# Double-buffered edge loads, one load per turn for edges and owner rows, and a new home for the window bases

A Trainium2 kernel in raw Bass, reviewed for correctness before it was run.

## The reference

~~~python
import numpy as np
import jax
import jax.numpy as jnp
def _softmax(x, axis=-1):
    return jax.nn.softmax(x, axis=axis)
def _gelu(x):
    return jax.nn.gelu(x, approximate=True)
def _silu(x):
    return jax.nn.silu(x)
def _sigmoid(x):
    return jax.nn.sigmoid(x)
def _layernorm(x, axis=-1, eps=1e-05):
    m = jnp.mean(x, axis=axis, keepdims=True)
    v = jnp.var(x, axis=axis, keepdims=True)
    return (x - m) / jnp.sqrt(v + eps)
def _scatter_add(tgt, idx, src, axis=0):
    return tgt.at[idx].add(src)
def _segment_sum(src, seg, n):
    return jax.ops.segment_sum(src, seg, n)
kernel_name = 'mk_gnn_preln_d2_gnn_r8_92948c'
def setup_inputs(seed: int=0):
    np.random.seed(seed)
    _w = jnp.asarray
    def _rec_inputs():
        import jax
        import jax.numpy as jnp
        _gk = jax.random.key(seed)
        x = -0.0009044 + 1 * jax.random.normal(jax.random.fold_in(_gk, 1), (12500, 32), jnp.float32)
        src = jax.random.randint(jax.random.fold_in(_gk, 2), (400000,), 0, 12500, jnp.int32)
        dst = jnp.minimum((12500 * jax.random.uniform(jax.random.fold_in(_gk, 3), (400000,)) ** 2.0).astype(jnp.int32), 99999)
        _o = jnp.argsort(dst, stable=True)
        src = src[_o]
        dst = dst[_o]
        edge_attr_16 = 0.000196303 + 1.00016 * jax.random.normal(jax.random.fold_in(_gk, 12), (400000, 16), jnp.float32)
        edge_attr_32 = -9.77346e-05 + 0.999888 * jax.random.normal(jax.random.fold_in(_gk, 13), (400000, 32), jnp.float32)
        return (x, src, dst, edge_attr_16, edge_attr_32)
    x, src, dst, edge_attr_16, edge_attr_32 = _rec_inputs()
    def _L0_gnn_setup():
        import jax, jax.numpy as jnp
        import numpy as np
        N = 6250
        E = 200000
        DN = 32
        DE = 16
        DI = DN + DE
        DH = 2 * DI
        def _linear_params(key, fan_in, fan_out, dtype=jnp.float32):
            k1, k2 = jax.random.split(key)
            bound = 1.0 / np.sqrt(fan_in)
            w = jax.random.uniform(k1, (fan_in, fan_out), dtype, -bound, bound)
            b = jax.random.uniform(k2, (fan_out,), dtype, -bound, bound)
            return (w, b)
        key = jax.random.key(seed)
        ks = jax.random.split(key, 7)
        x = jax.random.normal(ks[0], (N, DN), dtype=jnp.float32)
        edge_index = jax.random.randint(ks[1], (2, E), 0, N, dtype=jnp.int64)
        edge_attr = jax.random.normal(ks[2], (E, DE), dtype=jnp.float32)
        w1a, b1a = _linear_params(ks[3], DI, DH)
        w1b, b1b = _linear_params(ks[4], DH, DH)
        w2a, b2a = _linear_params(ks[5], DN + DH, DI)
        w2b, b2b = _linear_params(ks[6], DI, DN)
        return {'x': x, 'edge_index': edge_index, 'edge_attr': edge_attr, 'w1a': w1a, 'b1a': b1a, 'w1b': w1b, 'b1b': b1b, 'w2a': w2a, 'b2a': b2a, 'w2b': w2b, 'b2b': b2b}
    _L0_gnn_all = _L0_gnn_setup()
    _L0_gnn_in = {k: v for k, v in _L0_gnn_all.items() if k in ('w1a', 'b1a', 'w1b', 'b1b', 'w2a', 'b2a', 'w2b', 'b2b')}
    del _L0_gnn_all
    def _L1_gnn_setup():
        import jax, jax.numpy as jnp
        import numpy as np
        N_NODES = 6250
        N_EDGES = 200000
        D_FEAT = 32
        key = jax.random.key(seed)
        k1, k2, k3, k4 = jax.random.split(key, 4)
        node_feat = jax.random.normal(k1, (N_NODES, D_FEAT), dtype=jnp.float32)
        edge_feat = jax.random.normal(k2, (N_EDGES, D_FEAT), dtype=jnp.float32)
        eps = jnp.zeros((1,), dtype=jnp.float32)
        src = jax.random.randint(k3, (N_EDGES,), 0, N_NODES, dtype=jnp.int64)
        dst = jax.random.randint(k4, (N_EDGES,), 0, N_NODES, dtype=jnp.int64)
        return {'node_feat': node_feat, 'edge_feat': edge_feat, 'eps': eps, 'src': src, 'dst': dst}
    _L1_gnn_all = _L1_gnn_setup()
    _L1_gnn_in = {k: v for k, v in _L1_gnn_all.items() if k in ('eps',)}
    del _L1_gnn_all
    return {'x': x, 'src': src, 'dst': dst, 'edge_attr_16': edge_attr_16, 'edge_attr_32': edge_attr_32, 'L0_gnn_w1a': _L0_gnn_in['w1a'], 'L0_gnn_b1a': _L0_gnn_in['b1a'], 'L0_gnn_w1b': _L0_gnn_in['w1b'], 'L0_gnn_b1b': _L0_gnn_in['b1b'], 'L0_gnn_w2a': _L0_gnn_in['w2a'], 'L0_gnn_b2a': _L0_gnn_in['b2a'], 'L0_gnn_w2b': _L0_gnn_in['w2b'], 'L0_gnn_b2b': _L0_gnn_in['b2b'], 'L1_gnn_eps': _L1_gnn_in['eps']}
def reference(x, src, dst, edge_attr_16, edge_attr_32, L0_gnn_w1a, L0_gnn_b1a, L0_gnn_w1b, L0_gnn_b1b, L0_gnn_w2a, L0_gnn_b2a, L0_gnn_w2b, L0_gnn_b2b, L1_gnn_eps):
    import jax
    import jax.numpy as jnp
    def _L0_gnn_ref(x, edge_index, edge_attr, w1a, b1a, w1b, b1b, w2a, b2a, w2b, b2b):
        import jax, jax.numpy as jnp
        import numpy as np
        N = 6250
        E = 200000
        DN = 32
        DE = 16
        DI = DN + DE
        DH = 2 * DI
        def _linear_params(key, fan_in, fan_out, dtype=jnp.float32):
            k1, k2 = jax.random.split(key)
            bound = 1.0 / np.sqrt(fan_in)
            w = jax.random.uniform(k1, (fan_in, fan_out), dtype, -bound, bound)
            b = jax.random.uniform(k2, (fan_out,), dtype, -bound, bound)
            return (w, b)
        row = edge_index[0]
        col = edge_index[1]
        h = jnp.concatenate([x[row], edge_attr], axis=1)
        h = jnp.maximum(h @ w1a + b1a, 0.0)
        h = h @ w1b + b1b
        s = jax.ops.segment_sum(h, col, num_segments=x.shape[0])
        cnt = jax.ops.segment_sum(jnp.ones((col.shape[0],), x.dtype), col, num_segments=x.shape[0])
        agg = s / jnp.maximum(cnt, 1.0)[:, None]
        h2 = jnp.concatenate([x, agg], axis=1)
        h2 = jnp.maximum(h2 @ w2a + b2a, 0.0)
        return h2 @ w2b + b2b
    def _L1_gnn_ref(node_feat, edge_feat, eps, src, dst):
        import jax, jax.numpy as jnp
        import numpy as np
        N_NODES = 6250
        N_EDGES = 200000
        D_FEAT = 32
        m = jax.nn.relu(node_feat[src] + edge_feat)
        neigh = jax.ops.segment_sum(m, dst, num_segments=node_feat.shape[0])
        return (1.0 + eps[0]) * node_feat + neigh
    edge_index = jnp.stack([src, dst])
    h = jnp.maximum(_layernorm(x, axis=-1), 0.0)
    x = x + _L0_gnn_ref(h, edge_index, edge_attr_16, L0_gnn_w1a, L0_gnn_b1a, L0_gnn_w1b, L0_gnn_b1b, L0_gnn_w2a, L0_gnn_b2a, L0_gnn_w2b, L0_gnn_b2b)
    h = jnp.maximum(_layernorm(x, axis=-1), 0.0)
    x = x + _L1_gnn_ref(h, edge_attr_32, L1_gnn_eps, src, dst)
    return x
_drawn_inputs = setup_inputs
def setup_inputs(seed=0):
    import zlib
    import numpy as np
    out = dict(_drawn_inputs(seed))
    spreads = {}
    factors = {'edge_attr_16': 8.0,
     'L0_gnn_w1a': 8.0,
     'L0_gnn_b1a': 33.149,
     'L0_gnn_w1b': 6.31,
     'L0_gnn_b1b': 51.679,
     'L0_gnn_b2a': 30.821,
     'L0_gnn_b2b': 7.765}
    for name, (base, spread) in spreads.items():
        noise = np.random.default_rng([zlib.crc32(name.encode()), seed]).standard_normal(out[name].shape)
        drawn = base * np.exp(spread * noise) if base else spread * noise
        out[name] = jnp.asarray(drawn.astype(out[name].dtype))
    for name, factor in factors.items():
        out[name] = (out[name] * factor).astype(out[name].dtype)
    return out
~~~

## The kernel before

This version passed the check below.

Parts that the change does not touch are left out, as marked.

~~~python
from collections import namedtuple
from contextlib import ExitStack
import concourse.bass as bass
from concourse import mybir
P = 128
WINDOW = 48
WINDOW_SHARE_BITS = 16
WINDOW_SHARE = -(-(1 << WINDOW_SHARE_BITS) // WINDOW)
TILES = 5
CHUNK = TILES * P
SLOTS = 5
ROW_PAD = SLOTS
PIECE_BITS = 4
PICK_SLOTS = (0, 1, 2, 3, 4)
LN_EPS = 1e-5
F32 = mybir.dt.float32
F32R = mybir.dt.float32r
I32 = mybir.dt.int32
ALU = mybir.AluOpType
ACT = mybir.ActivationFunctionType
AX = mybir.AxisListType
Pick = namedtuple("Pick", "slot tile row place")
PICK_TABLE = (Pick(0, 4, 1, 0), Pick(1, 4, 2, 1), Pick(1, 3, 0, 5), Pick(2, 4, 3, 2), Pick(3, 4, 4, 3),
              Pick(3, 3, 5, 6), Pick(4, 4, 6, 4))
PICK_ROWS = len(PICK_TABLE)
LAYER_PICKS = ((tuple(pick for pick in PICK_TABLE if pick.tile == TILES - 1),) * 2,
               (PICK_TABLE, PICK_TABLE))
BATCH_SLOTS = ((0, 1), (2, 3), (4,))
BATCH_OF_SLOT = (0, 0, 1, 1, 2)
Turn = namedtuple("Turn", "half offset")
def number(turn):
    return 2 * turn.half + turn.offset
def odd(turn):
    return turn.offset % 2
def step_on(turn, steps):
    return Turn(turn.half, turn.offset + steps)
def before(turn, even_count, odd_count):
# ... lines 38 to 48 left out
def gnn_kernel(nc, x, src_cols, src_picks, dst_cols, dst_rows, edge16, edge32, w1a, b1a, w1b_t, b1b,
               w2a, b2a, w2b, b2b, eps, out):
    N, D = x.shape
    EDGE_ROWS = edge16.shape[1]
    D_EDGE = EDGE_ROWS // TILES
    PICK_ROW = P - D
    CHUNKS = edge16.shape[0]
    H1 = b1a.shape[0]
    H2 = b2a.shape[0]
    NP = 125
    BLOCKS = N // NP
    ITERS = CHUNKS // SLOTS
    SUMS = H1 + 1
    H2C = H2 + 1
    R_PAD = 64
    PSUM_COLS = 512
    LN_BLOCKS = 20
    LN_STEPS = BLOCKS // LN_BLOCKS
    GROUP = P // D
    GROUPS = BLOCKS // GROUP
    STEP_GROUPS = LN_BLOCKS // GROUP
    ROW_SLOTS = 4
    BATCH = 4
    BATCHES = BLOCKS // BATCH
    PAIRS = BATCH // 2
    AHEAD = 3
    PIECE = 1 << PIECE_BITS
    PIECES = -(-BLOCKS // PIECE)
    HIGH_BITS = 12
    OUT_BATCH = 10
    OUT_BATCHES = BLOCKS // OUT_BATCH
    LATE_ENDS = (20, 40, 60, 80, 92, 100)
    PLACES = ITERS * PICK_ROWS
    SUM_COLS = max(N + 2 * WINDOW, P * BLOCKS)
    TURN_SIDE = 32
    SIDES = P // TURN_SIDE
    VECTOR_BATCHES = 4
    TENSOR_BATCHES = OUT_BATCHES - VECTOR_BATCHES
    WIDES = 3
    SPLIT_ROWS = (slice(0, 112), slice(112, NP))
# ... lines 89 to 95 left out
    projected_rows = nc.dram_tensor("projected_rows", [N, H1], F32, kind="Internal").ap()
    hidden_rows = nc.dram_tensor("hidden_rows", [N, D], F32, kind="Internal").ap()
    base_rows = nc.dram_tensor("base_rows", [ITERS, ROW_PAD], I32, kind="Internal").ap()
    base_line = nc.dram_tensor("base_line", [ITERS, SLOTS], F32, kind="Internal").ap()
    owner_rows = nc.dram_tensor("owner_rows", [ITERS, PICK_ROWS, P], F32, kind="Internal").ap()
    far_rows = nc.dram_tensor("far_rows", [ITERS, ROW_PAD], I32, kind="Internal").ap()
    with ExitStack() as ctx:
        def sb(name, shape, dt=F32, scope=None):
            return (scope or ctx).enter_context(nc.sbuf_tensor(name, shape, dt))
        def sem(name):
            return ctx.enter_context(nc.semaphore(name))
# ... lines 107 to 129 left out
        sources = sb("sources", [P, CHUNKS, TILES], I32)
        destinations = sb("destinations", [P, CHUNKS, TILES], I32)
        offsets = destinations[:, :, :].bitcast(F32)
        places = sb("places", [P, ITERS, PICK_ROWS])
        low = sb("low", [P, SLOTS])
        high = sb("high", [P, SLOTS])
        low_i = sb("low_i", [P, ROW_PAD], I32)
        far_i = sb("far_i", [P, ROW_PAD], I32)
        far_n = sb("far_n", [P, ROW_PAD], I32)
        base_all = sb("base_all", [P, CHUNKS])
        bases = sb("bases", [1, ITERS * ROW_PAD], I32)
        fars = sb("fars", [1, ITERS * ROW_PAD], I32)
        far_max = sb("far_max", [1, 1])
        far_flag = sb("far_flag", [1, 1], I32)
        far_offset = sb("far_offset", [P, TILES])
        index = [sb(f"index{k}", [P, TILES], I32) for k in range(SLOTS)]
        edge_r = [sb(f"edge_r{k}", [P, TILES, D]) for k in range(SLOTS)]
        edge_t = [edge_r[k][:, :, :].rearrange("p t d -> p (t d)")[:, 0:P] for k in range(SLOTS)]
        gathered = [sb(f"gathered{k}", [P, TILES, H1]) for k in range(SLOTS)]
        messages = sb("messages", [P, SLOTS * TILES, SUMS])
        message = [messages[:, k * TILES:(k + 1) * TILES, :] for k in range(SLOTS)]
        owner_in = sb("owner_in", [P, PICK_ROWS, P])
        wide_rows = [sb(f"wide_rows{s}", [P, P]) for s in range(WIDES)]
        bank = [ctx.enter_context(nc.psum_tensor(f"bank{k}", [P, PSUM_COLS], F32)) for k in range(8)]
# ... lines 154 to 161 left out
        N_MEAN_WEIGHTS = 3
        N_LATE_WEIGHTS = 6
        far_staged = sem("far_staged")
        far_edge_in = sem("far_edge_in")
        far_multiplied = sem("far_multiplied")
        far_added = sem("far_added")
        far_moved = sem("far_moved")
        far_hot = sem("far_hot")
        far_window = sem("far_window")
        owners_out = sem("owners_out")
        owners_in = [[sem(f"owners_in{layer}_{b}") for b in range(len(BATCH_SLOTS))] for layer in range(2)]
        x_view = x.rearrange("(p b) f -> p b f", b=BLOCKS)
        out_view = out.rearrange("(p b) f -> p b f", b=BLOCKS)
        projected_view = projected_rows.rearrange("(p b) f -> p b f", b=BLOCKS)
        hidden_view = hidden_rows.rearrange("(p b) f -> p b f", b=BLOCKS)
        SCRATCH_EDGES = CHUNKS * TILES
        SCRATCH_ROWS = SCRATCH_EDGES + SLOTS * CHUNK
        SCRATCH = SCRATCH_ROWS + 5 * PLACES
# ... lines 180 to 188 left out
        FIRST_CODES = 4
        def move_rows(engine, to, of, done):
            for rows in SPLIT_ROWS:
                engine.dma_start(to(rows), of(rows)).then_inc(done, 16)
        ROWS_MOVED = 16 * len(SPLIT_ROWS)
        def rows_of_batch(picks, b):
            rows = [pick.row for pick in picks if pick.slot in BATCH_SLOTS[b]]
            return slice(min(rows), max(rows) + 1)
        def load_owners(layer, b, i):
            rows = rows_of_batch(LAYER_PICKS[layer][1], b)
            nc.sync.dma_start(owner_in[:, rows, :],
                              owner_rows[bass.ds(i, 1), rows, :].rearrange("o r e -> (o r) e").partition_broadcast(P)
                              ).then_inc(owners_in[layer][b], 16)
        def ln_blocks(step):
            return slice(step * LN_BLOCKS, (step + 1) * LN_BLOCKS)
        def norm_semaphores(layer):
            return {name: sem(f"{name}{layer}") for name in
                    ("totals", "averaged", "centred", "squared", "spreads", "rooted", "inverted", "normed")}
        def split_semaphores(layer):
# ... lines 208 to 255 left out
        def keep_high(act, masked, step, p):
            act.wait_ge(p["masked"], step + 1)
            nc.scalar.copy(part_high[0:NP, ln_blocks(step), :], masked[0:NP, :, :]).then_inc(p["high_copied"], 1)
        def gathered_rows(k, row):
            flat = gathered[k][:, :, :].rearrange("p t n -> p (t n)")[:, 0:TILES * row]
# ... lines 261 to 264 left out
        def groups_of(step):
            return range(step * STEP_GROUPS, (step + 1) * STEP_GROUPS)
        def borrowed_steps(flat, s):
            return flat[:, s * LN_BLOCKS * D:(s + 1) * LN_BLOCKS * D].rearrange("p (b f) -> p b f", f=D)
        def prepare(scope):
# ... lines 270 to 300 left out
            N_DIAGONALS = 2 * GROUP
            N_EDGE_WEIGHTS = TILES + 2
            LEAD = 2
            CODE_STEP = LN_STEPS - 2
            TURN_CODES_AFTER = GROUPS - 3
# ... lines 306 to 308 left out
            def moved(g):
                count = sum(by_scalar(h) == by_scalar(g) for h in range(g + 1))
                return (moved_by_scalar if by_scalar(g) else moved_by_vector), count
            def copy_projected(copy, on, g, done):
                on.wait_ge(products, g + 1)
                if g >= ROW_SLOTS:
                    on.wait_ge(rows_out[g % ROW_SLOTS], ROWS_MOVED * (g // ROW_SLOTS))
                copy(projected[0:NP, g % ROW_SLOTS, :, :],
                     bank[2 + g % 2][0:NP, 0:GROUP * H1].rearrange("p (j n) -> p j n", n=H1)).then_inc(done, 1)
            with nc.Block() as block:
                @block.sync
                def _(sp):
# ... lines 321 to 329 left out
                    for step in range(LEAD + 1, LN_STEPS):
                        load_nodes(step)
                    sp.dma_start(w1b_ext_t[0:H1, 0:H1], w1b_t).then_inc(mean_weights_in, 16)
                    sp.dma_start(w1b_ext_t[0:H1, H1:SUMS], b1b.unsqueeze(1)).then_inc(mean_weights_in, 16)
                    sp.dma_start(w2a_low[0:H1, :], w2a[D:D + H1, :]).then_inc(mean_weights_in, 16)
                    sp.dma_start(sources[:, :, :], src_cols).then_inc(sources_in, 16)
                    for g in range(GROUPS):
# ... lines 337 to 350 left out
                def _(act):
                    def copy_turned(g):
                        act.wait_ge(turned, g + 1)
                        if g >= 2:
                            act.wait_ge(self_products, g - 1)
                        nc.scalar.copy(hidden_t[:, g % 2, 0:NP], bank[g % 2][:, 0:NP]).then_inc(turned_copied, 1)
                    def copy_self(g):
                        act.wait_ge(self_products, g + 1)
# ... lines 359 to 365 left out
                    act.dma_start(w_edge[EDGE_ROWS:EDGE_ROWS + 1, :, :], spread(b1a.unsqueeze(0), TILES, 1)
                                  ).then_inc(edge_weights_in, 16)
                    act.dma_start(w_edge[PICK_ROW:P, TILES - 1, :], w1a[0:D, :]).then_inc(edge_weights_in, 16)
                    act.wait_ge(ln_eps_ready, 1)
                    for step in range(LEAD):
# ... lines 371 to 401 left out
                def _(pool):
# ... lines 403 to 418 left out
                    pool.wait_ge(fills, 1 + WIDES)
                    nc.gpsimd.memset(w_mean[H1:SUMS, H2:H2C], 1.0).then_inc(tail_fills, 1)
                    pool.wait_ge(tail_fills, 1)
                    nc.gpsimd.memset(sums[:, SCRATCH:SUM_COLS], 0.0).then_inc(tail_fills, 1)
                    for k in range(SLOTS):
                        nc.gpsimd.memset(message[k][:, :, H1:SUMS], 1.0).then_inc(tail_fills, 1)
                    pool.wait_ge(tail_fills, 2 + SLOTS)
                    for step in range(LN_STEPS):
# ... lines 427 to 467 left out
                def _(dve):
# ... lines 469 to 497 left out
                    def place():
                        nc.vector.scalar_tensor_tensor(out=places[:, :, :].rearrange("p i r -> p (i r)"),
                                                       in0=picked_source, scalar=float(-PIECE), in1=block_of,
                                                       op0=ALU.mult, op1=ALU.add).then_inc(places_ready, 1)
                    nc.vector.memset(ln_eps[:, :], LN_EPS).then_inc(ln_eps_ready, 1)
                    nc.vector.memset(zero_col[:, :], 0.0)
                    for k in range(SLOTS):
                        nc.vector.memset(edge_t[k][64:PICK_ROW, :], 1.0)
                    dve.wait_ge(counted, 2)
                    nc.vector.tensor_copy(window_f[:, :], window_i[:, :])
                    nc.vector.tensor_scalar(minus_piece[:, :], piece_i[:, :], -1.0, None, ALU.mult)
                    for step in range(LEAD):
                        dve.wait_ge(x_in[step], ROWS_MOVED)
                        centre(dve, step, norm)
# ... lines 512 to 514 left out
                    for step in range(LN_STEPS):
                        ahead = step + LEAD
                        for n, g in enumerate(groups_of(step)):
# ... lines 518 to 534 left out
                            if step == CODE_STEP + 1 and n == 2:
                                place()
                            if not by_scalar(g):
                                copy_projected(nc.vector.tensor_copy, dve, g, moved_by_vector)
                    dve.wait_ge(places_ready, 1)
                    copy_first_indices()
                    dve.wait_ge(codes_turned, 2)
                    nc.vector.memset(sums[:, SCRATCH_ROWS:SCRATCH], 0.0)
        def sum_near_windows(layer, scope):
            width, row, table = (SUMS, H1, projected_rows) if layer == 0 else (D, D, hidden_rows)
            edge_in = [sem(f"edge_in{layer}_{k}") for k in range(SLOTS)]
            gather_in = gathers_in[layer]
            multiplied = sem("multiplied") if layer == 0 else None
            added = sem(f"added{layer}")
            indexed = sem(f"indexed{layer}")
            rectified = sem(f"rectified{layer}")
            hot = sem(f"hot{layer}")
# ... lines 552 to 554 left out
            PICKS = [len(some) for some in picks]
            ROUND = sum(PICKS)
            NBATCHES = len(BATCH_SLOTS)
# ... lines 558 to 574 left out
            if layer:
# ... lines 576 to 578 left out
                turned_aside = sem("turned_aside")
                aside = slice(TENSOR_BATCHES * OUT_BATCH, BLOCKS)
                turned_sums = sb("turned_sums", [P, BLOCKS - TENSOR_BATCHES * OUT_BATCH, D], scope=scope)
            owner_hot = sb(f"owner_hot{layer}", [P, PIECES * PICKS[1] * P], F32R, scope=scope)
            hot_cols, placed_cols = SLOTS * TILES * WINDOW, 2 * PIECE * D
            if layer == 0:
                flat = hidden[:, :, :].rearrange("p b f -> p (b f)")[:, 0:hot_cols + placed_cols]
                onehots = flat[:, 0:hot_cols].rearrange("p (k t w) -> p k t w", k=SLOTS, w=WINDOW)
                onehot = [onehots[:, k, :, :] for k in range(SLOTS)]
                placed_flat = flat[:, hot_cols:hot_cols + placed_cols]
            else:
                onehot = [message[k][:, :, D:D + WINDOW] for k in range(SLOTS)]
                placed_flat = sb("placed", [P, placed_cols], scope=scope)[:, :]
            placed_halves = placed_flat.rearrange("p (s b f) -> p s b f", s=2, f=D)
            placed_rows = [placed_halves[:, half, :, :] for half in range(2)]
            places_flat = places[:, :, :].rearrange("p i r -> p (i r)")
            def batch_hot(b, parity):
                first = PIECES * P * sum(pick.slot < BATCH_SLOTS[b][0] for pick in picks[1])
                rows = rows_of_batch(picks[parity], b)
                return owner_hot[0:NP, first:first + PIECES * P * (rows.stop - rows.start)]
            def pick_hot(pick, j, parity):
                b = BATCH_OF_SLOT[pick.slot]
                hots = batch_hot(b, parity).rearrange("p (j s e) -> p j s e", j=PIECES, e=P)
                return hots[:, j, pick.row - rows_of_batch(picks[parity], b).start, :]
            if layer == 0:
                LOOK, SELECT = 3, 3
# ... lines 605 to 607 left out
            else:
                LOOK, SELECT = 2, 1
# ... lines 610 to 615 left out
            GEN_STEP = (0, 1, 3) if layer == 0 else (0, 2, 4)
            piece_order = [0, PIECES - 1, *range(1, PIECES - 1)]
            products_of_a_pick = [(j, part) for j in piece_order for part in (part_high, part_low)]
            def picks_of(k, turn):
                return [n for n, pick in enumerate(picks[odd(turn)]) if pick.slot == k]
            def tiles_in(k, parity):
                return TILES - sum(pick.slot == k for pick in picks[parity])
            def picks_before(turn):
# ... lines 624 to 634 left out
            FIRST, BEFORE_LAST, LAST = Turn(0, 0), Turn(0, ITERS - 2), Turn(0, ITERS - 1)
            HALVES = (ITERS - 1) // 2
            with nc.Block(no_gpsimd_drain=True) as block:
                @block.sync
                def _(sp):
                    def exchange_bounds():
# ... lines 641 to 644 left out
                        sp.wait_ge(bounds_out, 48)
                        sp.dma_start(base_all[:, :], base_line.rearrange("i s -> (i s)").partition_broadcast(P)
                                     ).then_inc(bounds_in, 16)
                        sp.dma_start(bases[:, :], base_rows.rearrange("i s -> (i s)").unsqueeze(0)
                                     ).then_inc(bounds_in, 16)
                        sp.dma_start(fars[:, :], far_rows.rearrange("i s -> (i s)").unsqueeze(0)
                                     ).then_inc(bounds_in, 16)
                    def load_first_edges(k):
                        if layer == 0:
                            sp.dma_start(edge_t[k][0:EDGE_ROWS, :],
                                         edge16[k, :, :]).then_inc(edge_in[k], 16)
                        else:
                            sp.dma_start(edge_r[k][:, :, :], edge32[k, :, :, :]).then_inc(edge_in[k], 16)
                    load_first_edges(0)
                    if layer == 0:
                        sp.wait_ge(owners_out, ROWS_MOVED)
                        for b in range(NBATCHES):
                            load_owners(layer, b, 0)
                    for k in range(1, SLOTS):
                        load_first_edges(k)
                    if layer == 0:
                        sp.dma_start(destinations[:, :, :], dst_cols).then_inc(destinations_in, 16)
                        exchange_bounds()
                        sp.dma_start(eps_col[:, :], eps.partition_broadcast(P)).then_inc(late_weights_in, 16)
                        sp.dma_start(bias_self[:, :], b2a.partition_broadcast(P)).then_inc(late_weights_in, 16)
                        for j in range(2):
                            sp.dma_start(w_out[j * R_PAD:j * R_PAD + H2, j, :], w2b).then_inc(late_weights_in, 16)
                            sp.dma_start(w_out[j * R_PAD + H2:j * R_PAD + H2C, j, :],
                                         b2b.unsqueeze(0)).then_inc(late_weights_in, 16)
                    with sp.Fori(0, ITERS - 1) as i:
                        for b in range(NBATCHES):
                            sp.wait_ge(owners_hot[b], i + 1)
                            load_owners(layer, b, i + 1)
                    if layer:
                        for q in range(TENSOR_BATCHES):
                            sp.wait_ge(joined, q + 1)
                            move_rows(sp, lambda rows: out_view[rows, out_blocks(q), :],
                                      lambda rows: nodes[rows, out_blocks(q), :], stored)
                        sp.wait_ge(stored, ROWS_MOVED * (TENSOR_BATCHES + 1))
                @block.gpsimd
# ... lines 685 to 704 left out
                def _(pe):
                    def sum_pieces(n, turn):
                        pick, home = picks[odd(turn)][n], place_in_round(n, turn)
                        pe.wait_ge(owners_hot[BATCH_OF_SLOT[pick.slot]], number(turn) + 1)
                        pe.wait_ge(pieces_placed, picks_before(turn) + (n + ROUND + 1 - since(pick_home, home)))
                        for m, (j, part) in enumerate(products_of_a_pick):
# ... lines 711 to 716 left out
                    def turn_pick(n, turn):
                        pe.wait_ge(picked, picks_before(turn) + (n + ROUND + 1))
                        pe.wait_ge(picks_copied, picks_before(turn) + (n + ROUND))
                        nc.tensor.transpose(bank[7][:, 0:P], wide_rows[wide_home[place_in_round(n, turn)]][:, :],
                                            ident[:, :]).then_inc(picks_turned, 1)
                    def edge_products(k, turn):
                        i = number(turn)
                        pe.wait_ge(edge_in[k], 16 * i + 16)
                        pe.wait_ge(picks_copied, picks_before(turn) + (picks_of(k, turn)[0] + ROUND + 1))
                        pe.wait_ge(rectified, SLOTS * i + (k + SLOTS + 1 - since(edge_home, k)))
                        nc.tensor.matmul(bank[edge_home[k]][:, 0:TILES * H1], edge_t[k][:, :],
                                         w_edge[:, :, :].rearrange("p t n -> p (t n)"),
                                         start=True, stop=True).then_inc(multiplied, 1)
                    def scatter(k, turn):
                        i = number(turn)
                        pe.wait_ge(rectified, SLOTS * i + (k + SLOTS + 1))
                        pe.wait_ge(hot, SLOTS * i + (k + 1))
                        pe.wait_ge(summed, SLOTS * i + (k + SLOTS + 1 - len(window_banks)))
                        for t in range(TILES):
                            last = nc.tensor.matmul(bank[window_home(k, turn)][0:width, 0:WINDOW],
# ... lines 737 to 755 left out
                    pe.sem_inc(windows, SLOTS)
                    pe.wait_ge(ramps_ready, (layer + 1) * len(ramp))
                    pe.sem_inc(pieces_summed, ROUND)
                    if layer == 0:
# ... lines 760 to 780 left out
                    if layer:
                        pe.wait_ge(summed, SLOTS * ITERS + SLOTS)
                        for q in range(TENSOR_BATCHES):
                            for j in range(OUT_BATCH):
                                last = nc.tensor.transpose(bank[q][0:NP, j * D:(j + 1) * D],
                                                           sums[0:D, q * OUT_BATCH + j:N:BLOCKS], ident[0:D, 0:D])
                            last.then_inc(turned, 1)
                @block.scalar
                def _(act):
                    def make_hots(b, turn):
                        i, past = number(turn), step_on(turn, -1)
                        used = [n for k in BATCH_SLOTS[b] for n in picks_of(k, past)]
                        act.wait_ge(owners_in[layer][b], 16 * i + 16)
                        act.wait_ge(pieces_summed, picks_before(past) + (ROUND + used[-1] + 1))
                        whole_batch = batch_hot(b, odd(turn))
                        hots = whole_batch.rearrange("p (j e) -> p j e", j=PIECES)
                        rows = owner_in[0:NP, rows_of_batch(picks[odd(turn)], b), :].rearrange("p r e -> p (r e)")
                        for j in range(PIECES):
                            last = nc.scalar.activation(hots[:, j, :], rows, ACT.Square,
                                                        bias=minus_piece[0:NP, j:j + 1], scale=1.0)
                        last.then_inc(squares_up, 1)
                        act.wait_ge(squares_up, NBATCHES * i + (b + 1))
                        nc.scalar.activation(whole_batch, whole_batch.bitcast(F32), ACT.Relu, bias=1.0,
                                             scale=-1.0).then_inc(owners_hot[b], 1)
                    def copy_pick(n, turn):
                        act.wait_ge(picks_turned, picks_before(turn) + (n + ROUND + 1))
                        slot = picks[odd(turn)][n].slot
                        act.wait_ge(multiplied, SLOTS * number(turn) + (slot + 1))
                        nc.scalar.copy(edge_t[slot][PICK_ROW:P, :], bank[7][PICK_ROW:P, 0:P]).then_inc(picks_copied, 1)
                    def rectify(k, turn):
                        i = number(turn)
                        act.wait_ge(windows, SLOTS * i + (k + 1))
                        act.wait_ge(added, SLOTS * i + (k + SLOTS + 1))
                        tiles = TILES
                        if layer == 0:
                            tiles = tiles_in(k, odd(turn))
                            act.wait_ge(multiplied, SLOTS * i + (k + SLOTS + 1))
                            nc.scalar.activation(message[k][:, TILES - 1, 0:row],
                                                 bank[edge_home[k]][:, (TILES - 1) * H1:TILES * H1], ACT.Relu)
                        nc.scalar.activation(message[k][:, 0:tiles, 0:row], gathered_rows(k, row)[:, 0:tiles, :],
                                             ACT.Relu).then_inc(rectified, 1)
                    def load_edges(k, i):
                        if layer == 0:
                            act.dma_start(edge_t[k][0:EDGE_ROWS, :],
                                          edge16[bass.ds(SLOTS * i + k, 1), :, :].rearrange("o d e -> (o d) e")
                                          ).then_inc(edge_in[k], 16)
                        else:
                            act.dma_start(edge_r[k][:, :, :],
                                          edge32[bass.ds(SLOTS * i + k, 1), :, :, :].rearrange("o p t d -> (o p) t d")
                                          ).then_inc(edge_in[k], 16)
                    def chunks(turn, last=False):
                        for k in range(SLOTS):
                            rectify(k, turn)
                            if not last:
                                load_edges(k, number(turn) + 1)
                            if layer == 0 and not (last and k + 2 >= SLOTS):
                                later, slot = at(turn, k + 2)
                                for n in picks_of(slot, later):
                                    copy_pick(n, later)
                            if not last:
                                for b in range(NBATCHES):
                                    if GEN_STEP[b] == k:
                                        make_hots(b, step_on(turn, 1))
# ... lines 844 to 869 left out
                def _(dve):
# ... lines 871 to 891 left out
                    def find_offsets():
                        dve.wait_ge(bounds_in, 48)
                        dve.wait_ge(destinations_in, 16)
                        nc.vector.tensor_tensor(offsets, destinations[:, :, :],
                                                spread(base_all[:, :], TILES, 2), ALU.subtract).then_inc(offset_ready, 1)
                        dve.wait_ge(offset_ready, 1)
                    def finish_preparation():
# ... lines 899 to 905 left out
                    def select(n, turn):
# ... lines 907 to 920 left out
                        else:
                            dve.wait_ge(rectified, SLOTS * number(turn) + (pick.slot + 1))
                            rows = gathered_rows(pick.slot, row)[:, pick.tile, :]
                        nc.vector.tensor_reduce(rows, placed[:, :, :].rearrange("p b f -> p f b"),
# ... lines 925 to 932 left out
                    def add_edges(k, turn):
                        i, counts = number(turn), [16 * tiles_in(k, parity) for parity in range(2)]
                        dve.wait_ge(gather_in[k], before(turn, *counts) + counts[odd(turn)])
                        if layer == 0:
                            dve.wait_ge(multiplied, SLOTS * i + (k + SLOTS + 1))
                            tiles = tiles_in(k, odd(turn))
                            other = bank[edge_home[k]][:, 0:tiles * H1].rearrange("p (t n) -> p t n", n=H1)
                        else:
                            dve.wait_ge(edge_in[k], 16 * i + 16)
                            dve.wait_ge(picked, picks_before(turn) + (picks_of(k, turn)[-1] + ROUND + 1))
                            tiles = TILES
                            other = edge_r[k][:, :, :]
                        rows = gathered_rows(k, row)[:, 0:tiles, :]
                        nc.vector.tensor_tensor(rows, rows, other, ALU.add).then_inc(added, 1)
                    def add_window(k, turn):
                        i = number(turn)
                        base = dve.value_load(bases[0:1, bass.ds(ROW_PAD * i + k, 1)], min_val=0, max_val=N - 1)
                        dve.wait_ge(windows, SLOTS * i + (k + SLOTS + 1))
                        dve.wait_ge(summed, SLOTS * i + (k + SLOTS))
# ... lines 952 to 1006 left out
                    def turn_side(side):
                        rows = slice(side * TURN_SIDE, (side + 1) * TURN_SIDE)
                        across = sums[0:D, side * TURN_SIDE * BLOCKS:(side + 1) * TURN_SIDE * BLOCKS].rearrange(
                            "f (p b) -> f b p", b=BLOCKS)[:, aside, :]
                        nc.vector.transpose(turned_sums[rows, :, :], across).then_inc(turned_aside, 1)
                    def join(q):
                        b = out_blocks(q)
# ... lines 1014 to 1026 left out
        def sum_far_windows(layer):
# ... lines 1028 to 1038 left out
            def chunk_messages(i, k):
                chunk = SLOTS * i + k
                with nc.Block() as block:
                    @block.sync
                    def _(sp):
                        sp.dma_start(index[0][:, :], src_cols[:, bass.ds(chunk, 1), :].rearrange("p o t -> p (o t)")
                                     ).then_inc(staged, 16)
                        if layer == 0:
                            sp.dma_start(edge_t[0][0:EDGE_ROWS, :], edge16[bass.ds(chunk, 1), :, :].rearrange(
                                "o d e -> (o d) e")).then_inc(edge_in, 16)
                        else:
                            sp.dma_start(edge_r[0][:, :, :], edge32[bass.ds(chunk, 1), :, :, :].rearrange(
                                "o p t d -> (o p) t d")).then_inc(edge_in, 16)
                    @block.gpsimd
                    def _(pool):
                        pool.wait_ge(staged, 16)
                        for t in range(TILES):
                            pool.indirect_dma_start(
                                gathered_rows(0, row)[:, t, :], None, table,
                                bass.IndirectOffsetOnAxis(ap=index[0][:, t:t + 1], axis=0)
                            ).then_inc(gather_in[k], 16)
                    @block.tensor
                    def _(pe):
                        if layer == 0:
                            pe.wait_ge(edge_in, 16)
                            nc.tensor.matmul(bank[0][:, 0:TILES * H1], edge_t[0][0:EDGE_ROWS + 1, :],
                                             w_edge[0:EDGE_ROWS + 1, :, :].rearrange("p t n -> p (t n)"),
                                             start=True, stop=True).then_inc(multiplied, 1)
                    @block.scalar
                    def _(act):
                        act.wait_ge(added, 1)
                        nc.scalar.activation(message[0][:, :, 0:row], gathered_rows(0, row), ACT.Relu)
                    @block.vector
                    def _(dve):
                        nc.vector.tensor_copy(far_offset[:, :], offsets[:, bass.ds(chunk, 1), :].rearrange(
                            "p o t -> p (o t)"))
                        dve.wait_ge(gather_in[k], 16 * TILES * i + (gathers_done[k] + 16 * TILES))
                        if layer == 0:
                            dve.wait_ge(multiplied, 1)
                            other = bank[0][:, 0:TILES * H1].rearrange("p (t n) -> p t n", n=H1)
                        else:
                            dve.wait_ge(edge_in, 16)
                            other = edge_r[0][:, :, :]
                        nc.vector.tensor_tensor(gathered_rows(0, row), gathered_rows(0, row), other,
                                                ALU.add).then_inc(added, 1)
                clear(staged, edge_in, multiplied, added)
            def add_window(base, w):
                with nc.Block() as block:
                    @block.vector
# ... lines 1088 to 1123 left out
        def update_nodes(scope):
# ... lines 1125 to 1143 left out
            LATE_STEPS = len(LATE_ENDS)
# ... lines 1145 to 1147 left out
            SPLIT_AFTER = 6
# ... lines 1149 to 1154 left out
            TURN, OUTPUT = AHEAD, AHEAD + 2
            def blocks(q):
                return slice(q * BATCH, (q + 1) * BATCH)
            with nc.Block(no_gpsimd_drain=True) as block:
# ... lines 1159 to 1234 left out
                def _(dve):
# ... lines 1236 to 1282 left out
                    mask_late_high(split_last[0])
                    scale(dve, LATE_STEPS - 1, norm, late_blocks)
                    for step in split_last[1:]:
                        mask_late_high(step)
                @block.sync
                def _(sp):
                    for b in range(len(BATCH_SLOTS)):
                        load_owners(1, b, 0)
                    for step in range(LATE_STEPS):
                        sp.wait_ge(normed, step + 1)
                        move_rows(sp, lambda rows: hidden_view[rows, late_blocks(step), :],
                                  lambda rows: hidden[rows, late_blocks(step), :], hidden_out)
                    sp.wait_ge(hidden_out, ROWS_MOVED * LATE_STEPS)
                @block.gpsimd
# ... lines 1297 to 1317 left out
def kernel(**inputs):
# ... lines 1319 to 1338 left out
    args = [nc.dram_tensor(f"in_{k}", v.shape, _mybir.dt.from_np(v.dtype), kind="ExternalInput").ap()
            for k, v in arrays.items()]
    out = nc.dram_tensor("out_0", a["x"].shape, F32, kind="ExternalOutput").ap()
# ... lines 1342 to 1345 left out
~~~

## The change

Each turn handles five chunks. The change replaces the five per-slot edge DMAs of a turn with one DMA into half of a doubled buffer `edges`, so the next turn's edges arrive while the current ones are in use. The three owner-row DMAs of a turn also become one, released as soon as the Square pass has read `owner_in`. To pay for the larger edge buffer, `base_all` moves into a part of `hidden` that layer 0 leaves idle.

~~~diff
--- before.py
+++ after.py
@@ -135,17 +135,21 @@
         high = sb("high", [P, SLOTS])
         low_i = sb("low_i", [P, ROW_PAD], I32)
         far_i = sb("far_i", [P, ROW_PAD], I32)
         far_n = sb("far_n", [P, ROW_PAD], I32)
-        base_all = sb("base_all", [P, CHUNKS])
         bases = sb("bases", [1, ITERS * ROW_PAD], I32)
         fars = sb("fars", [1, ITERS * ROW_PAD], I32)
         far_max = sb("far_max", [1, 1])
         far_flag = sb("far_flag", [1, 1], I32)
         far_offset = sb("far_offset", [P, TILES])
         index = [sb(f"index{k}", [P, TILES], I32) for k in range(SLOTS)]
-        edge_r = [sb(f"edge_r{k}", [P, TILES, D]) for k in range(SLOTS)]
-        edge_t = [edge_r[k][:, :, :].rearrange("p t d -> p (t d)")[:, 0:P] for k in range(SLOTS)]
+        edges = sb("edges", [P, 2 * SLOTS, TILES * D])
+        def slots_of(parity):
+            return slice(parity * SLOTS, (parity + 1) * SLOTS)
+        def edge_r(k, parity):
+            return edges[:, parity * SLOTS + k, :].rearrange("p (t d) -> p t d", d=D)
+        def edge_t(k, parity):
+            return edges[:, parity * SLOTS + k, 0:P]
         gathered = [sb(f"gathered{k}", [P, TILES, H1]) for k in range(SLOTS)]
         messages = sb("messages", [P, SLOTS * TILES, SUMS])
         message = [messages[:, k * TILES:(k + 1) * TILES, :] for k in range(SLOTS)]
         owner_in = sb("owner_in", [P, PICK_ROWS, P])
@@ -168,9 +172,9 @@
         far_moved = sem("far_moved")
         far_hot = sem("far_hot")
         far_window = sem("far_window")
         owners_out = sem("owners_out")
-        owners_in = [[sem(f"owners_in{layer}_{b}") for b in range(len(BATCH_SLOTS))] for layer in range(2)]
+        owners_in = [sem(f"owners_in{layer}") for layer in range(2)]
         x_view = x.rearrange("(p b) f -> p b f", b=BLOCKS)
         out_view = out.rearrange("(p b) f -> p b f", b=BLOCKS)
         projected_view = projected_rows.rearrange("(p b) f -> p b f", b=BLOCKS)
         hidden_view = hidden_rows.rearrange("(p b) f -> p b f", b=BLOCKS)
@@ -193,13 +197,12 @@
         ROWS_MOVED = 16 * len(SPLIT_ROWS)
         def rows_of_batch(picks, b):
             rows = [pick.row for pick in picks if pick.slot in BATCH_SLOTS[b]]
             return slice(min(rows), max(rows) + 1)
-        def load_owners(layer, b, i):
-            rows = rows_of_batch(LAYER_PICKS[layer][1], b)
-            nc.sync.dma_start(owner_in[:, rows, :],
-                              owner_rows[bass.ds(i, 1), rows, :].rearrange("o r e -> (o r) e").partition_broadcast(P)
-                              ).then_inc(owners_in[layer][b], 16)
+        def load_owners(layer, i):
+            nc.sync.dma_start(owner_in[:, :, :],
+                              owner_rows[bass.ds(i, 1), :, :].rearrange("o r e -> (o r) e").partition_broadcast(P)
+                              ).then_inc(owners_in[layer], 16)
         def ln_blocks(step):
             return slice(step * LN_BLOCKS, (step + 1) * LN_BLOCKS)
         def norm_semaphores(layer):
             return {name: sem(f"{name}{layer}") for name in
@@ -500,10 +503,9 @@
                                                        in0=picked_source, scalar=float(-PIECE), in1=block_of,
                                                        op0=ALU.mult, op1=ALU.add).then_inc(places_ready, 1)
                     nc.vector.memset(ln_eps[:, :], LN_EPS).then_inc(ln_eps_ready, 1)
                     nc.vector.memset(zero_col[:, :], 0.0)
-                    for k in range(SLOTS):
-                        nc.vector.memset(edge_t[k][64:PICK_ROW, :], 1.0)
+                    nc.vector.memset(edges[64:PICK_ROW, :, 0:P], 1.0)
                     dve.wait_ge(counted, 2)
                     nc.vector.tensor_copy(window_f[:, :], window_i[:, :])
                     nc.vector.tensor_scalar(minus_piece[:, :], piece_i[:, :], -1.0, None, ALU.mult)
                     for step in range(LEAD):
@@ -541,9 +543,9 @@
                     dve.wait_ge(codes_turned, 2)
                     nc.vector.memset(sums[:, SCRATCH_ROWS:SCRATCH], 0.0)
         def sum_near_windows(layer, scope):
             width, row, table = (SUMS, H1, projected_rows) if layer == 0 else (D, D, hidden_rows)
-            edge_in = [sem(f"edge_in{layer}_{k}") for k in range(SLOTS)]
+            edge_in = sem(f"edge_in{layer}")
             gather_in = gathers_in[layer]
             multiplied = sem("multiplied") if layer == 0 else None
             added = sem(f"added{layer}")
             indexed = sem(f"indexed{layer}")
@@ -581,9 +583,11 @@
                 turned_sums = sb("turned_sums", [P, BLOCKS - TENSOR_BATCHES * OUT_BATCH, D], scope=scope)
             owner_hot = sb(f"owner_hot{layer}", [P, PIECES * PICKS[1] * P], F32R, scope=scope)
             hot_cols, placed_cols = SLOTS * TILES * WINDOW, 2 * PIECE * D
             if layer == 0:
-                flat = hidden[:, :, :].rearrange("p b f -> p (b f)")[:, 0:hot_cols + placed_cols]
+                hidden_flat = hidden[:, :, :].rearrange("p b f -> p (b f)")
+                flat = hidden_flat[:, 0:hot_cols + placed_cols]
+                base_all = hidden_flat[:, hot_cols + placed_cols:hot_cols + placed_cols + CHUNKS]
                 onehots = flat[:, 0:hot_cols].rearrange("p (k t w) -> p k t w", k=SLOTS, w=WINDOW)
                 onehot = [onehots[:, k, :, :] for k in range(SLOTS)]
                 placed_flat = flat[:, hot_cols:hot_cols + placed_cols]
             else:
@@ -648,21 +652,17 @@
                         sp.dma_start(bases[:, :], base_rows.rearrange("i s -> (i s)").unsqueeze(0)
                                      ).then_inc(bounds_in, 16)
                         sp.dma_start(fars[:, :], far_rows.rearrange("i s -> (i s)").unsqueeze(0)
                                      ).then_inc(bounds_in, 16)
-                    def load_first_edges(k):
-                        if layer == 0:
-                            sp.dma_start(edge_t[k][0:EDGE_ROWS, :],
-                                         edge16[k, :, :]).then_inc(edge_in[k], 16)
-                        else:
-                            sp.dma_start(edge_r[k][:, :, :], edge32[k, :, :, :]).then_inc(edge_in[k], 16)
-                    load_first_edges(0)
+                    if layer == 0:
+                        sp.dma_start(edges[0:EDGE_ROWS, slots_of(0), 0:P],
+                                     edge16[0:SLOTS, :, :].rearrange("k d e -> d k e")).then_inc(edge_in, 16)
+                    else:
+                        sp.dma_start(edges[:, slots_of(0), :],
+                                     edge32[0:SLOTS, :, :, :].rearrange("k p t d -> p k (t d)")).then_inc(edge_in, 16)
                     if layer == 0:
                         sp.wait_ge(owners_out, ROWS_MOVED)
-                        for b in range(NBATCHES):
-                            load_owners(layer, b, 0)
-                    for k in range(1, SLOTS):
-                        load_first_edges(k)
+                        load_owners(layer, 0)
                     if layer == 0:
                         sp.dma_start(destinations[:, :, :], dst_cols).then_inc(destinations_in, 16)
                         exchange_bounds()
                         sp.dma_start(eps_col[:, :], eps.partition_broadcast(P)).then_inc(late_weights_in, 16)
@@ -671,11 +671,10 @@
                             sp.dma_start(w_out[j * R_PAD:j * R_PAD + H2, j, :], w2b).then_inc(late_weights_in, 16)
                             sp.dma_start(w_out[j * R_PAD + H2:j * R_PAD + H2C, j, :],
                                          b2b.unsqueeze(0)).then_inc(late_weights_in, 16)
                     with sp.Fori(0, ITERS - 1) as i:
-                        for b in range(NBATCHES):
-                            sp.wait_ge(owners_hot[b], i + 1)
-                            load_owners(layer, b, i + 1)
+                        sp.wait_ge(squares_up, NBATCHES * i + NBATCHES)
+                        load_owners(layer, i + 1)
                     if layer:
                         for q in range(TENSOR_BATCHES):
                             sp.wait_ge(joined, q + 1)
                             move_rows(sp, lambda rows: out_view[rows, out_blocks(q), :],
@@ -720,12 +719,12 @@
                         nc.tensor.transpose(bank[7][:, 0:P], wide_rows[wide_home[place_in_round(n, turn)]][:, :],
                                             ident[:, :]).then_inc(picks_turned, 1)
                     def edge_products(k, turn):
                         i = number(turn)
-                        pe.wait_ge(edge_in[k], 16 * i + 16)
+                        pe.wait_ge(edge_in, 16 * i + 16)
                         pe.wait_ge(picks_copied, picks_before(turn) + (picks_of(k, turn)[0] + ROUND + 1))
                         pe.wait_ge(rectified, SLOTS * i + (k + SLOTS + 1 - since(edge_home, k)))
-                        nc.tensor.matmul(bank[edge_home[k]][:, 0:TILES * H1], edge_t[k][:, :],
+                        nc.tensor.matmul(bank[edge_home[k]][:, 0:TILES * H1], edge_t(k, odd(turn)),
                                          w_edge[:, :, :].rearrange("p t n -> p (t n)"),
                                          start=True, stop=True).then_inc(multiplied, 1)
                     def scatter(k, turn):
                         i = number(turn)
@@ -789,9 +788,9 @@
                 def _(act):
                     def make_hots(b, turn):
                         i, past = number(turn), step_on(turn, -1)
                         used = [n for k in BATCH_SLOTS[b] for n in picks_of(k, past)]
-                        act.wait_ge(owners_in[layer][b], 16 * i + 16)
+                        act.wait_ge(owners_in[layer], 16 * i + 16)
                         act.wait_ge(pieces_summed, picks_before(past) + (ROUND + used[-1] + 1))
                         whole_batch = batch_hot(b, odd(turn))
                         hots = whole_batch.rearrange("p (j e) -> p j e", j=PIECES)
                         rows = owner_in[0:NP, rows_of_batch(picks[odd(turn)], b), :].rearrange("p r e -> p (r e)")
@@ -805,9 +804,10 @@
                     def copy_pick(n, turn):
                         act.wait_ge(picks_turned, picks_before(turn) + (n + ROUND + 1))
                         slot = picks[odd(turn)][n].slot
                         act.wait_ge(multiplied, SLOTS * number(turn) + (slot + 1))
-                        nc.scalar.copy(edge_t[slot][PICK_ROW:P, :], bank[7][PICK_ROW:P, 0:P]).then_inc(picks_copied, 1)
+                        nc.scalar.copy(edge_t(slot, odd(turn))[PICK_ROW:P, :], bank[7][PICK_ROW:P, 0:P]
+                                       ).then_inc(picks_copied, 1)
                     def rectify(k, turn):
                         i = number(turn)
                         act.wait_ge(windows, SLOTS * i + (k + 1))
                         act.wait_ge(added, SLOTS * i + (k + SLOTS + 1))
@@ -818,22 +818,23 @@
                             nc.scalar.activation(message[k][:, TILES - 1, 0:row],
                                                  bank[edge_home[k]][:, (TILES - 1) * H1:TILES * H1], ACT.Relu)
                         nc.scalar.activation(message[k][:, 0:tiles, 0:row], gathered_rows(k, row)[:, 0:tiles, :],
                                              ACT.Relu).then_inc(rectified, 1)
-                    def load_edges(k, i):
+                    def load_edges(turn):
+                        i, slots = number(turn), slots_of(odd(turn))
                         if layer == 0:
-                            act.dma_start(edge_t[k][0:EDGE_ROWS, :],
-                                          edge16[bass.ds(SLOTS * i + k, 1), :, :].rearrange("o d e -> (o d) e")
-                                          ).then_inc(edge_in[k], 16)
+                            act.dma_start(edges[0:EDGE_ROWS, slots, 0:P],
+                                          edge16[bass.ds(SLOTS * i, SLOTS), :, :].rearrange("k d e -> d k e")
+                                          ).then_inc(edge_in, 16)
                         else:
-                            act.dma_start(edge_r[k][:, :, :],
-                                          edge32[bass.ds(SLOTS * i + k, 1), :, :, :].rearrange("o p t d -> (o p) t d")
-                                          ).then_inc(edge_in[k], 16)
+                            act.dma_start(edges[:, slots, :],
+                                          edge32[bass.ds(SLOTS * i, SLOTS), :, :, :].rearrange("k p t d -> p k (t d)")
+                                          ).then_inc(edge_in, 16)
                     def chunks(turn, last=False):
                         for k in range(SLOTS):
                             rectify(k, turn)
-                            if not last:
-                                load_edges(k, number(turn) + 1)
+                            if k == 0 and not last:
+                                load_edges(step_on(turn, 1))
                             if layer == 0 and not (last and k + 2 >= SLOTS):
                                 later, slot = at(turn, k + 2)
                                 for n in picks_of(slot, later):
                                     copy_pick(n, later)
@@ -937,12 +938,12 @@
                             dve.wait_ge(multiplied, SLOTS * i + (k + SLOTS + 1))
                             tiles = tiles_in(k, odd(turn))
                             other = bank[edge_home[k]][:, 0:tiles * H1].rearrange("p (t n) -> p t n", n=H1)
                         else:
-                            dve.wait_ge(edge_in[k], 16 * i + 16)
+                            dve.wait_ge(edge_in, 16 * i + 16)
                             dve.wait_ge(picked, picks_before(turn) + (picks_of(k, turn)[-1] + ROUND + 1))
                             tiles = TILES
-                            other = edge_r[k][:, :, :]
+                            other = edge_r(k, odd(turn))
                         rows = gathered_rows(k, row)[:, 0:tiles, :]
                         nc.vector.tensor_tensor(rows, rows, other, ALU.add).then_inc(added, 1)
                     def add_window(k, turn):
                         i = number(turn)
@@ -1043,12 +1044,12 @@
                     def _(sp):
                         sp.dma_start(index[0][:, :], src_cols[:, bass.ds(chunk, 1), :].rearrange("p o t -> p (o t)")
                                      ).then_inc(staged, 16)
                         if layer == 0:
-                            sp.dma_start(edge_t[0][0:EDGE_ROWS, :], edge16[bass.ds(chunk, 1), :, :].rearrange(
+                            sp.dma_start(edge_t(0, 0)[0:EDGE_ROWS, :], edge16[bass.ds(chunk, 1), :, :].rearrange(
                                 "o d e -> (o d) e")).then_inc(edge_in, 16)
                         else:
-                            sp.dma_start(edge_r[0][:, :, :], edge32[bass.ds(chunk, 1), :, :, :].rearrange(
+                            sp.dma_start(edge_r(0, 0), edge32[bass.ds(chunk, 1), :, :, :].rearrange(
                                 "o p t d -> (o p) t d")).then_inc(edge_in, 16)
                     @block.gpsimd
                     def _(pool):
                         pool.wait_ge(staged, 16)
@@ -1060,9 +1061,9 @@
                     @block.tensor
                     def _(pe):
                         if layer == 0:
                             pe.wait_ge(edge_in, 16)
-                            nc.tensor.matmul(bank[0][:, 0:TILES * H1], edge_t[0][0:EDGE_ROWS + 1, :],
+                            nc.tensor.matmul(bank[0][:, 0:TILES * H1], edge_t(0, 0)[0:EDGE_ROWS + 1, :],
                                              w_edge[0:EDGE_ROWS + 1, :, :].rearrange("p t n -> p (t n)"),
                                              start=True, stop=True).then_inc(multiplied, 1)
                     @block.scalar
                     def _(act):
@@ -1077,9 +1078,9 @@
                             dve.wait_ge(multiplied, 1)
                             other = bank[0][:, 0:TILES * H1].rearrange("p (t n) -> p t n", n=H1)
                         else:
                             dve.wait_ge(edge_in, 16)
-                            other = edge_r[0][:, :, :]
+                            other = edge_r(0, 0)
                         nc.vector.tensor_tensor(gathered_rows(0, row), gathered_rows(0, row), other,
                                                 ALU.add).then_inc(added, 1)
                 clear(staged, edge_in, multiplied, added)
             def add_window(base, w):
@@ -1285,10 +1286,9 @@
                     for step in split_last[1:]:
                         mask_late_high(step)
                 @block.sync
                 def _(sp):
-                    for b in range(len(BATCH_SLOTS)):
-                        load_owners(1, b, 0)
+                    load_owners(1, 0)
                     for step in range(LATE_STEPS):
                         sp.wait_ge(normed, step + 1)
                         move_rows(sp, lambda rows: hidden_view[rows, late_blocks(step), :],
                                   lambda rows: hidden[rows, late_blocks(step), :], hidden_out)
~~~

## The check

The check is the build for the chip, then a run in the instruction-level simulator with its race detector on. The run must end, and the outputs must be finite and agree with the reference within bounds. The ways it can end:

A. it passes
B. a data race: two accesses to the same memory (SBUF, PSUM or DRAM) that nothing orders, a PSUM bank conflict among them
C. a semaphore race: a wait that different increments can meet, or an increment or clear that is not ordered with a wait and can change what the wait sees
D. deadlock or hang: instructions wait on each other for ever, whether the build finds the cycle, the simulator stops, or the run times out
E. NaN or inf turns up in an output or on the way
F. wrong values: finite, but they differ from the reference by more than the check allows
G. a read of memory that was never written or still holds another tile's data, or an access out of bounds
H. the build refuses the kernel: no space, an operand or instruction that the hardware rules do not allow, or a check of the builder such as low-precision accumulation
I. the chip stops the program with an error

## The review, before the run

**Edge halves reused.** The shapes give 625 chunks, so `ITERS` is 125. `load_edges(step_on(turn, 1))` writes half (i+1)%2, last read in turn i-1.
- It is issued after `rectify(0, turn)`, which waits for `added` ≥ 5i+6. The neighbouring waits imply a head start of `SLOTS`, so 5i+1 real additions are done. That covers every `add_edges(k, i-1)`, the layer 1 readers.
- In layer 0 `rectify` also waits for `multiplied` ≥ 5i+6, so every `edge_products` matmul of turn i-1 has finished.
- PE and DVE work in order, so both counters cover all five slots. The halves do not race.

**Parity.** `number` is 2·half+offset and `odd` is offset%2, so they agree. Offset 2 gives half 0. The last turn, 124, is even, and the turn before it loads it into half 0. The final slice is 620 to 625, within bounds.

**`edge_in` as one semaphore.** Turn i needs 16i+16. Load i+1 is issued only after PE (layer 0) or DVE (layer 1) has seen load i complete. Two loads therefore never share the count in flight, and SP's first load cannot mix with ACT's. The maximum is 2000.

**Liveness of edge loads.** Slot 0's load stays where it was, after `rectify(0, i)`. The other four are issued earlier than before, so no new cycle appears.

**Pick rows.** `copy_pick` writes partitions 96–127 of `edge_t(slot, odd(turn))`, while the edge DMA writes 0–79, so they are disjoint. Its wait for `multiplied` ≥ 5i+slot+1 covers the matmul of turn i-1. The last reader of that half was turn i-2, so the wait is stricter than needed.

**Ones rows.** `edges[64:PICK_ROW, :, 0:P]` covers all ten slots, and row 80 keeps its 1.0 after the DMA. Layer 0 never reads columns 128–159; layer 1 loads all 160.

**Owner rows.** `make_hots` increments `squares_up` once per batch, after the last of its seven Squares.
- SP waits for `NBATCHES * i + NBATCHES`, so all three batches of turn i have read `owner_in`. The Relu does not read it, so waiting for `owners_hot` was unnecessary.
- The in-place Relu already relied on the same increment to cover all seven Squares.
- Batch 2 of turn i is built in turn i-1, at k=3 or k=4. Load i+1 therefore does not depend on the wait it feeds at k=0 of turn i, and there is no cycle.
- Waits run to 372, and turns 0–123 produce that many increments.
- Layer 0 now also reads rows 0 and 5 of `owner_rows`. Layer 1 already read them with no later semaphore than `owners_out`, and SP still waits for `ROWS_MOVED` first.

**`base_all` inside `hidden`.** One-hots take columns 0–1199 and `placed` 1200–2223. `base_all` takes 2224–2848 of 3200.
- Prepare's accesses to `hidden` are behind its `nc.Block()`. DVE reads the bases after `bounds_in` ≥ 48, and `update_nodes` rewrites `hidden` in a later block.
- The remaining doubt is a hidden reader of that tail, such as the elided body of `finish_preparation`. The visible overlay code names none, and the first 2224 columns were already destroyed in layer 0.
- The name is bound only for layer 0. `exchange_bounds` is called only there, and `find_offsets` can only belong there because it rewrites `destinations` in place.

**Layouts.** `"k d e -> d k e"` gives [80, 5, 128] and `"k p t d -> p k (t d)"` gives [128, 5, 160]. Both match their destinations, t and d are adjacent in DRAM, and no dtype changes on the HWDGE path. The far path uses `(0, 0)` for both load and read.

**Space.** `edges` adds 3200 bytes per partition and `base_all` gives back 2500, a net 700. The Trainium skill's SBUF page leaves about 208 KiB usable. The visible layer 1 buffers come to roughly 195 KiB, with some small ones unseen.

**Numerics.** The values and their arithmetic are unchanged.

The place deserving the least trust is `base_all` in `hidden`, together with the net SBUF growth, because part of that code is not shown.

A 82%, B 6%, C 2%, D 2%, E 1%, F 2%, G 1%, H 4%, I 0%.

Forecast: A.

## The result

The version passed the check. It also gave the right result on a Trainium2 chip.

## Why

**The two halves of `edges`.** `load_edges(step_on(turn, 1))` is issued in turn i right after `rectify(0, turn)`. That call waits for `added` at 5i + 6. With the head start of five that the neighbouring waits imply, 5i + 1 additions have then finished.

DVE works in order, so all five additions of turn i-1 are among them. In layer 0 the same call waits for `multiplied` at 5i + 6, which covers the five matmuls of turn i-1 in the same way. Turn i-1 was the last reader of half (i+1)%2, so the DMA finds it free.

The parity is what makes one early load legal. At that point only slot 0 of turn i is known to be consumed. Had the batched load gone into a single half, nothing would have kept it from overwriting slots 1 to 4 while PE or DVE still needed them.

**One `edge_in`.** Each load adds 16 and turn i waits for 16i + 16. Load i+1 is issued only after the matmul (layer 0) or the addition (layer 1) of slot 0 in turn i, which itself waited for load i. So at most one load counts at a time.

Five separate DMAs on this semaphore with the same wait would have let 16 increments from any mix of the five release turn 0, and later turns sooner still; that form would need 80 per turn.

**Row of ones.** Row 80 of each slot multiplies the bias row of `w_edge`, and the DMA writes only rows 0 to 79. `nc.vector.memset(edges[64:PICK_ROW, :, 0:P], 1.0)` covers all ten slots. Filling only the first half would have left odd turns reading bytes never written.

**Pick rows.** `copy_pick` writes partitions 96 to 127 of `edge_t(slot, odd(turn))` and layer 0's edge DMA writes 0 to 79, so the two never meet. The matmul uses the same parity.

**`owner_in`.** SP waits with `sp.wait_ge(squares_up, NBATCHES * i + NBATCHES)`. Each `make_hots` raises `squares_up` once, after the last of its seven Squares. Three increments per turn mean every batch of turn i has read its rows. The Relu that follows works on `owner_hot` only.

A wait for `NBATCHES * i + 1` would have let the load overwrite the rows of batches 1 and 2. The chain does not close on itself. Batch 2 of turn i is built in turn i-1, at k = 3 or 4, and the first wait for load i+1 comes at k = 0 of turn i.

**`base_all`.** One-hots and `placed` take columns 0 to 2223 of `hidden`. The bases take 2224 to 2848, and a row has 3200. `find_offsets` waits for `bounds_in` at 48 before reading. The name is now local to layer 0 of `sum_near_windows`, so a use left elsewhere in the kernel would have failed while the program was being built.

**Space.** `edges` costs 3200 bytes per partition more and `base_all` gives back 2500. The build accepted the net 700.

**Not settled.** The initial increments of `added`, `multiplied` and `rectified`, and the writer behind `owners_out`, were read from the waits around them. No run with one of these parts altered is shown, so each slip above is worked out from the code and not run. The pass shows the whole held, not which wait was tight.

## On a chip

On a chip a DMA's engines finish independently and completions of two loads sharing a semaphore can mix, as the Trainium skill's page "DMA: Bandwidth & Descriptors" explains. Here the code keeps one load in flight on `edge_in` and one on `owners_in`, and the version also gave the right result on a Trainium2 chip; how many chip runs were made is not shown.

## The review in hindsight

The forecast was right. The step that decided it was the count in "Edge halves reused": `rectify(0, turn)` waits for `added` at 5i + 6, which leaves 5i + 1 real additions and so the whole of turn i-1. The review then used the same point in the code to show that "Two loads therefore never share the count in flight", which closes the merged `edge_in`. The owner rows were closed the same way, by asking which instruction last reads `owner_in` and finding the Square rather than the Relu.

One argument does not stand alone. "Layer 1 already read them with no later semaphore than `owners_out`" does not by itself show that rows 0 and 5 had landed by the time of layer 0's first load, because layer 1's first load is issued much later, in `update_nodes`. What carries the point is the layer 0 wait for `ROWS_MOVED`, which the review also names, provided that the move behind it, which is not shown, writes all seven rows. Layer 0's Squares skip rows 0 and 5, which protects the values but would not excuse a race.

The doubt over `base_all` could have been narrowed for other uses of the name: once the outer definition is gone, such a use outside layer 0 of `sum_near_windows` fails at build. It remained fair for other readers of the tail of `hidden`.

## What to carry to other kernels

When several loads are merged into one that is issued early, count what the issuing engine has really waited for at that line and check that it covers every reader of the whole destination; if it covers only the first slot, the load has to be issued later or go to memory whose readers the wait does cover, such as a second half chosen by parity. When several DMA semaphores become one, show that each load is issued only after the previous one was seen complete, or that the wait takes the total of the loads in flight, since the Trainium skill's DMA page warns that two loads in flight on one semaphore can satisfy a wait early. When a buffer is doubled, check that constant rows are filled in both halves. When a wait is moved earlier, name the last instruction that reads the buffer and confirm that the new semaphore is raised after it for every batch.
